# A change to a kernel

A Trainium2 kernel in raw Bass. Each change is traced through the code before it is run; then its result is given, and at the end why.

## The inputs

From the reference program:

~~~python
kernel_name = 'mk_metaformer_d1_conv_nhwc256_r2_ea769a'
~~~

The reference program's inputs, by name, type and shape:

~~~text
x: float32 [4, 64, 64, 128]
L0_conv_Wr: float32 [128, 32]
L0_conv_br: float32 [32]
L0_conv_gamma: float32 [32]
L0_conv_beta: float32 [32]
L0_conv_mean: float32 [32]
L0_conv_var: float32 [32]
L0_conv_Ws: float32 [32, 144]
L0_conv_bs: float32 [144]
L0_conv_Wi: float32 [128, 128]
L0_conv_bi: float32 [128]
L0_ffn_W_gat: float32 [128, 16]
L0_ffn_att_src: float32 [4, 4]
L0_ffn_att_dst: float32 [4, 4]
L0_ffn_b_gat: float32 [16]
L0_ffn_ln_gamma: float32 [16]
L0_ffn_ln_beta: float32 [16]
L0_ffn_W1: float32 [4, 128, 256]
L0_ffn_b1: float32 [4, 256]
L0_ffn_W2: float32 [4, 256, 128]
L0_ffn_b2: float32 [4, 128]
L0_ffn_edge_index: int32 [2, 524288]
~~~

## The kernel

This version passes the check below. Parts that the changes do not touch are left out, as marked.

~~~python
from contextlib import ExitStack
import concourse.bass as bass
from concourse import mybir
F32 = mybir.dt.float32
BF16 = mybir.dt.bfloat16
I32 = mybir.dt.int32
ALU = mybir.AluOpType
ACT = mybir.ActivationFunctionType
AX = mybir.AxisListType
P = 128
NB, NY, NX, C = 4, 64, 64, 128
M = NB * NY * NX
PAIRS = NB // 2
TILES = M // P
EDGES = 524288
COLS = EDGES // P
LOG_E, LOG_C = 19, 12
SRC_BITS = 14
SINK = M
KEY_BASE = 2 * M
DROPPED = 4 * M
KK, GROUPS = 9, 16
TAPS = KK * C
CR = 32
HEADS, EXPERTS, HID = 4, 4, 256
HE = HEADS * EXPERTS
ROW = HE + HEADS
NODE = ROW + HEADS
ST = 2 * HEADS + HE
QUARTER = COLS // 4
QUARTERS = (0, 2, 1, 3)
T = 64
MIN_STEPS = 3
MOST_SHARED = 6
BIG = 1.0e30
ROWS = 4
CHUNKS = NY // ROWS
TOK = ROWS * P
LV = 64
SKIP = float(1 << 20)
TR, FA = True, False
def some(n):
    return not isinstance(n, int) or n > 0
def metaformer_block(nc, x, Wr, br, gamma, beta, mean, var, Ws, bs, Wi, bi,
# ... lines 45 to 47 left out
    with ctx:
        def sb(name, shape, dt=F32, where=ctx):
            return where.enter_context(nc.sbuf_tensor("sb_" + name, shape, dt))
        def dram(name, shape, dt=F32):
            return nc.dram_tensor("scr_" + name, shape, dt, kind="Internal").ap()
        def sem(name):
            return ctx.enter_context(nc.semaphore(name))
# ... lines 55 to 64 left out
        tails_d = dram("tails", [P, ST])
# ... lines 66 to 72 left out
        partf = sb("partf", [P, 1])
# ... lines 74 to 102 left out
        edge_i = sb("edge_i", [P, 10], I32)
        edge_f = sb("edge_f", [P, 12])
        adst0 = sb("adst0", [P, HEADS])
        endf = sb("endf", [P, 1])
        keyb = sb("keyb", [P, 1 + 2 * T], I32)
        bank = [ctx.enter_context(nc.psum_tensor(f"bank{i}", [P, 512], F32)) for i in range(8)]
# ... lines 109 to 151 left out
        state = sb("state", [P, 2, T + 1, ST])
# ... lines 153 to 155 left out
        fixs = sb("fixs", [P, ST])
# ... lines 157 to 180 left out
        def sems(names):
            return [sem(n) for n in names.split()]
# ... lines 183 to 205 left out
        dch_in, dch_used, rows_in, state_out, tnT_back, y_out = (
            sems(f"{n}0 {n}1") for n in ("dch_in", "dch_used", "rows_in", "state_out", "tnT_back", "y_out"))
# ... lines 208 to 219 left out
        def pair_rows(t, q, i2, c):
            return t[2 * q + i2, ds(c * ROWS, ROWS), :, :].rearrange("r x f -> x r f")
        def by_tile(t, i):
            return t.rearrange("(q a y x) -> q y a x", q=PAIRS, a=2, x=NX)[i]
# ... lines 224 to 228 left out
        def over(row, n, where=1):
            v = row.unsqueeze(where)
            shape = list(v.shape)
            shape[where] = n
            return v.to_broadcast(shape)
        def sort_plan():
            steps, before = LOG_C * (LOG_C - 1) // 2 + 1 + LOG_C, []
            for k in range(LOG_C + 1, LOG_E + 1):
                before.append(steps % 2)
                steps += 1 + k - LOG_C
                before.append(steps % 2)
                steps += 1 + LOG_C
            return before, steps % 2
        key_before, key_at_end = sort_plan()
        sorted_keys = key_bufs[key_at_end]
        def params():
            col = [(bn[:, k:k + 1], v.unsqueeze(1)) for k, v in enumerate((br, gamma, beta, mean, var))]
            return col + [
                (wr[:, :], Wr), (ws[0:CR, :], Ws), (ws[CR:CR + 1, :], bs.unsqueeze(0)), (wi[:, :], Wi),
                (wgat[:, 0:HE], W_gat),
                (att[:, 0], att_src.rearrange("h e -> (h e)").partition_broadcast(P)),
                (att[:, 1], att_dst.rearrange("h e -> (h e)").partition_broadcast(P)),
            ] + [(bi3[j:j + 1, j * C:(j + 1) * C], bi.unsqueeze(0)) for j in range(3)]
        def late_params():
            return ([(gat_p[:, k], v.partition_broadcast(P)) for k, v in enumerate((b_gat, ln_gamma, ln_beta))]
                    + [(w1[:, e], W1[e]) for e in range(EXPERTS)]
                    + [(w2[:, e], W2[e].rearrange("(a p) f -> p a f", a=2)) for e in range(EXPERTS)]
                    + [(b2r[:, :], b2.rearrange("e f -> (e f)").unsqueeze(0))]
                    + [(b1c[:, e], b1[e].rearrange("(a p) -> p a", a=2)) for e in range(EXPERTS)])
        def more(i, n):
            return not isinstance(i, int) or i + n < PAIRS * CHUNKS
        def after(q, c, n):
            if isinstance(c, int) and c + n >= CHUNKS:
                return q + 1, c + n - CHUNKS
            return q, c + n
# ... lines 264 to 277 left out
        def halves(ap, g):
            return ap.rearrange("p (h d l) -> p h d l", d=2, l=1 << g)
        block = ctx.enter_context(nc.Block())
        @block.sync
        def _(sp):
            def put(to, of, s):
                sp.dma_start(to, of).then_inc(s, 16)
# ... lines 285 to 290 left out
            def load_xa(q, c, u):
                for i2 in (0, 1):
                    put(xa[i2::2, u], pair_rows(x_v, q, i2, c), xa_in[u])
            def load_xb(q, c, u):
                for i2 in (0, 1):
                    put(xb[i2::2, u], pair_rows(x_v, q, i2, c), xb_in[u])
# ... lines 297 to 330 left out
            def store_nodes(q):
                sp.wait_ge(node_ready, CHUNKS * (q + 1))
                for i2 in (0, 1):
                    b = (2 * q + i2) * NY * NX
                    part_of = node[i2::2, q * NY:(q + 1) * NY]
                    put(node_d[b:b + NY * NX].rearrange("(y x) f -> x y f", x=NX),
                        part_of[:, :, 0:ROW], node_stored)
                    put(adst_d[b:b + NY * NX].rearrange("(y x) f -> x y f", x=NX),
                        part_of[:, :, ROW:NODE], node_stored)
# ... lines 340 to 361 left out
            turn_ends(1)
            steps = sp.value_load(cnti[0:1, 0:1], min_val=MIN_STEPS, max_val=COLS // (2 * T))
            sp.wait_ge(border_found, 48)
            put(borders_d, edge_i[:, 0:2], border_stored)
            sp.wait_ge(border_stored, 16)
            with nc.allow_non_contiguous_dma(reason="one key per run"):
                put(chk[0:1, 0:2], borders_d.rearrange("p a -> a p").unsqueeze(0), border_loaded)
            sp.wait_ge(node_stored, 16 * 8)
            put(last_row[:, :], node_d[M - 1].partition_broadcast(P), late_loaded)
            with nc.allow_non_contiguous_dma(reason="columns of a few numbers"):
                for to, of in late_params():
                    put(to, of, late_loaded)
            sp.wait_ge(adst0_loaded, 16)
            sp.wait_ge(starts_scattered, 16 * TILES)
            put(starts_runs[:, 0], adst0[:, :], first_stored)
            sp.wait_ge(first_stored, 16)
            def edge_step(k):
                for u in (0, 1):
                    if some(k):
                        sp.wait_ge(dch_used[u], k)
                    put(dch[:, u], starts_runs[:, ds((2 * k + u) * T, T)], dch_in[u])
                for u in (0, 1):
                    sp.wait_ge(state_ready, 2 * k + u + 1)
                    put(state_runs[:, ds((2 * k + u) * T, T)], state[:, u, 1:], state_out[u])
            edge_step(0)
            with sp.Fori(1, steps) as k:
                edge_step(k)
            for u in (0, 1):
                sp.wait_ge(state_out[u], 16 * steps)
            put(tails_d, state[:, 1, T], tails_stored)
            sp.wait_ge(tails_stored, 16)
            put(tails, tails_d.unsqueeze(0), tails_loaded)
            sp.wait_ge(chain_ready, 1)
            put(chain_d.unsqueeze(0), chx, chain_stored)
            sp.wait_ge(chain_stored, 16)
            put(cprev[:, :], chain_d[0:P], cprev_loaded)
            for u in (0, 1):
                sp.wait_ge(y_out[u], 16 * PAIRS * CHUNKS // 2)
            for b in range(4):
                put(hid_y[:, b], y_d[b], tokens_in[b])
                put(x2_in[:, b], x2_d[b], tokens_in[b])
            def store_step(q, c4, b):
                g, turn = CHUNKS * q + 4 * c4 + b, CHUNKS // 4 * q + c4
                sp.wait_ge(mixed, g + 1)
                for i2 in (0, 1):
                    put(pair_rows(out_v, q, i2, 4 * c4 + b),
                        x2_in[i2::2, b].rearrange("p (r f) -> p r f", f=C), out_stored[b])
                if more(g, 4):
                    put(hid_y[:, b], y_d[ds(g + 4, 1)].squeeze(0), tokens_in[b])
                    sp.wait_ge(out_stored[b], 32 * (turn + 1))
                    put(x2_in[:, b], x2_d[ds(g + 4, 1)].squeeze(0), tokens_in[b])
# ... lines 413 to 421 left out
        def _(pool):
# ... lines 423 to 446 left out
            def gather(to, table, index, s, bound=None):
                kw = {} if bound is None else dict(bounds_check=bound, oob_is_err=False)
                pool.indirect_dma_start(to, None, table, bass.IndirectOffsetOnAxis(ap=index, axis=0),
                                        **kw).then_inc(s, 16)
            def scatter(table, index, of, s, bound):
                pool.indirect_dma_start(table, bass.IndirectOffsetOnAxis(ap=index, axis=0), of, None,
                                        bounds_check=bound, oob_is_err=False).then_inc(s, 16)
# ... lines 454 to 465 left out
            one_key = keys_d.bitcast(I32).unsqueeze(1)
            gather(edge_i[:, 0:1], step_rows, keys_at[:, :], border_found)
            gather(edge_i[:, 1:2], one_key, border_at[:, 0:1], border_found)
            gather(edge_i[:, 2:3], one_key, border_at[:, 1:2], border_found, EDGES - 1)
            pool.wait_ge(grid_ready, 1)
            pool.wait_ge(zeros_stored, 16 * zeros)
            for t in range(TILES):
                if t % ROWS == 0:
                    pool.wait_ge(node_ready, t // ROWS + 1)
                scatter(starts_d, posi[:, 1, t:t + 1], node[:, t, ROW:NODE], starts_scattered, EDGES - 1)
            pool.wait_ge(consts_made, 6)
            pool.wait_ge(border_ready, 1)
            pool.wait_ge(node_stored, 16 * 8)
            gather(adst0[:, :], adst_d, edge_i[:, 6:7], adst0_loaded)
            gather(endf[:, :], ends_d[0].unsqueeze(1), edge_i[:, 8:9], end_found)
            steps = pool.value_load(cnti[0:1, 0:1], min_val=MIN_STEPS, max_val=COLS // (2 * T))
            with pool.Fori(0, steps) as k:
                for u in (0, 1):
                    pool.wait_ge(sources_ready, 2 * k + u + 1)
                    pool.tensor_tensor(step_i[:, u], srcs[:, u], no_offset[:, :], ALU.add)
                    pool.drain()
                    if u == 1:
                        gather(keyb[:, 1:], step_rows, keys_at[:, :], keys_in)
                    for j in range(T):
                        gather(rows_g[:, u, j], node_d, step_i[:, u, j:j + 1], rows_in[u])
            pool.wait_ge(end_found, 16)
            pool.wait_ge(fix_placed, 1)
            pool.wait_ge(cprev_loaded, 16)
            gather(fixs[:, :], state_d, edge_i[:, 7:8], fix_got, EDGES - 1)
            pool.wait_ge(fix_ready, 1)
            scatter(state_d, edge_i[:, 7:8], fixo[:, :], fix_stored, EDGES - 1)
            pool.wait_ge(fix_stored, 16)
            pool.wait_ge(agg_cleared, 1)
            for t in range(TILES):
                gather(agg[:, t], state_d, posi[:, 0, t:t + 1], agg_got[t // (TILES // 2)], EDGES - 1)
        @block.tensor
        def _(pe):
            pe.wait_ge(consts_made, 5)
            for n in range(2 * (LOG_E - LOG_C)):
                src = key_bufs[key_before[n]]
                for i, b in enumerate(2 * quarter + h for quarter in QUARTERS for h in (0, 1)):
                    if i % 2 == 0:
                        pe.wait_ge(phase_sorted, 4 * n + i // 2 + 1)
                    for m in range(4):
                        last = pe.transpose(bank[b][:, m * P:(m + 1) * P],
                                            src[:, (4 * b + m) * P:(4 * b + m + 1) * P], ident[:, :])
                    last.then_inc(flipped, 1)
            pe.wait_ge(params_loaded, 16 * len(params()))
            pe.wait_ge(bn_ready, 2)
            pe.wait_ge(bias_placed, 16 * 6)
            def turn_conv(i, u):
                pe.wait_ge(normed1, i + 1)
                if some(i):
                    pe.wait_ge(xnT_ready, i)
                for r in range(ROWS):
                    last = pe.transpose(bank[0][:, r * P:(r + 1) * P], xn[:, u, r], ident[:, :])
                last.then_inc(turned1, 1)
# ... lines 523 to 544 left out
            def turn_tokens(i):
                pe.wait_ge(normed2, i + 1)
                if some(i):
                    pe.wait_ge(tnT_ready, i)
                for r in range(ROWS):
                    last = pe.transpose(bank[6][:, r * P:(r + 1) * P], tn[:, r], ident[:, :])
                last.then_inc(turned2, 1)
            def node_products(i, u):
                pe.wait_ge(tnT_ready, i + 1)
                if some(i):
                    pe.wait_ge(node_ready, i)
                for r in range(ROWS):
                    last = pe.matmul(bank[7][:, r * NODE:(r + 1) * NODE], tnT[:, u, r * P:(r + 1) * P],
                                     wgat[:, :], start=TR, stop=TR)
                last.then_inc(node_psum, 1)
            def chunk_products(q, c2, u):
                i = CHUNKS * q + 2 * c2 + u
                if some(i):
                    turn_tokens(i - 1)
                if more(i, 2):
                    turn_conv(i + 2, u)
                if some(i):
                    node_products(i - 1, 1 - u)
                if more(i, 2):
                    conv_products(i + 2, u)
# ... lines 570 to 572 left out
            def turn_ends(k):
                pe.wait_ge(ends_ordered, k + 1)
                pe.wait_ge(node_ready, PAIRS * CHUNKS if k else 2 * ends_turn - 1)
                for a in (0, 1):
                    last = pe.transpose(bank[7][:, (2 + a) * P:(3 + a) * P], endO[:, a], ident[:, :])
                last.then_inc(ends_turned, 1)
                pe.wait_ge(ends_taken, k + 1)
# ... lines 580 to 615 left out
        def _(act):
# ... lines 617 to 639 left out
            def first_root(i):
                act.wait_ge(stats1, i + 1)
                act.activation(sd[:, 0], mv[:, 0, :, 1], ACT.Sqrt, bias=eps[:, 0:1]).then_inc(root1, 1)
            def take_conv(i, u):
                act.wait_ge(turned1, i + 1)
                if some(i - 1):
                    act.wait_ge(w_psum, i - 1)
                act.activation(xnT[:, u, :, 2:P + 2], bank[0][:, :].rearrange("p (r t) -> p r t", t=P),
                               ACT.Copy).then_inc(xnT_ready, 1)
# ... lines 649 to 661 left out
            def weight_copies(i, u):
                act.wait_ge(w_psum, i + 1)
                if some(i - 1):
                    act.wait_ge(conv_done, i - 1)
                for b in (0, 1):
                    last = act.activation(wv[:, u, 2 * b:2 * b + 2].rearrange("p r k -> p (r k)"),
                                          bank[2 + b][:, 0:2 * KK * GROUPS], ACT.Copy)
                last.then_inc(w_ready, 1)
            def second_root(i):
                act.wait_ge(conv_done, i + 1)
                act.activation(sd[:, 1], mv[:, 1, :, 1], ACT.Sqrt, bias=eps[:, 1:2]).then_inc(root2, 1)
            def take_tokens(i, u, turn):
                act.wait_ge(turned2, i + 1)
                if some(i - 1):
                    act.wait_ge(node_psum, i - 1)
                if some(turn):
                    act.wait_ge(tnT_out[u], 16 * turn)
                act.activation(tnT[:, u], bank[6][:, :], ACT.Copy).then_inc(tnT_ready, 1)
            def node_copies(i):
                act.wait_ge(node_psum, i + 1)
                act.activation(node[:, ds(ROWS * i, ROWS)].rearrange("p r f -> p (r f)"),
                               bank[7][:, 0:ROWS * NODE], ACT.Copy).then_inc(node_ready, 1)
# ... lines 684 to 704 left out
            def take_ends(k):
                act.wait_ge(ends_turned, k + 1)
                act.activation(endG[:, 2 * k:2 * k + 2].rearrange("p a t -> p (a t)"),
                               bank[7][:, 2 * P:4 * P], ACT.Copy).then_inc(ends_taken, 1)
# ... lines 709 to 735 left out
            def edge_exponentials(k, u):
                act.wait_ge(scored, 2 * k + u + 1)
                act.activation(ex[:, :, :, :], ex[:, :, :, :], ACT.Exp).then_inc(weighed, 1)
            steps = act.value_load(cnti[0:1, 0:1], min_val=MIN_STEPS, max_val=COLS // (2 * T))
            shared = act.value_load(cnti[0:1, 2:3], min_val=MIN_STEPS - 1, max_val=MOST_SHARED)
            for g in range(4):
# ... lines 742 to 750 left out
            with act.Fori(2 * past_first + 4, PAIRS * CHUNKS // 2) as g2:
                for v in (0, 1):
                    expert_copies(2 * g2 + v, v, g2)
            with act.Fori(shared, steps) as k:
                for u in (0, 1):
                    edge_exponentials(k, u)
# ... lines 757 to 771 left out
        def _(dve):
            flush = dve.drain
            dve.wait_ge(consts_made, 5)
            for k in range(LOG_E - LOG_C):
                dve.tensor_scalar(sign_i[:, k:k + 1], part[:, :], k, 1,
                                  ALU.logical_shift_right, ALU.bitwise_and)
            dve.tensor_copy(partf[:, :], part[:, :])
            for k, v in enumerate((1e-6, 1e-5, 1e-3)):
                dve.memset(eps[:, k:k + 1], v)
            dve.memset(zero[:, :], 0.0)
            dve.memset(keyb[:, 0:1], 0)
            dve.memset(edge_i[:, 2:3], 0).then_inc(prev_zero, 1)
            for k in (0, 1):
                dve.tensor_scalar(target[:, k], target[:, k], SRC_BITS, None, ALU.logical_shift_left)
            flush()
            dve.tensor_scalar(signs[:, :], sign_i[:, :], -2.0, 1.0, ALU.mult, ALU.add).then_inc(small_ready, 1)
            dve.wait_ge(dst_loaded, 16)
            dve.wait_ge(src_loaded, 16)
            dst, src = key_bufs[0].bitcast(I32), key_bufs[1].bitcast(I32)
            cls, gone = tmp_a.bitcast(I32), tmp_b.bitcast(I32)
            dve.tensor_scalar(src, src, 0, M - 1, ALU.max, ALU.min)
            dve.tensor_scalar(gone, dst, M, DROPPED, ALU.is_ge, ALU.mult)
            flush()
            dve.tensor_scalar(dst, dst, M, None, ALU.min)
            dve.tensor_scalar(cls, src, M - 1, SINK, ALU.is_ge, ALU.mult)
            flush()
            dve.scalar_tensor_tensor(out=dst, in0=dst, scalar=KEY_BASE, in1=cls, op0=ALU.add, op1=ALU.add)
            flush()
            dve.tensor_tensor(dst, dst, gone, ALU.max)
            flush()
            dve.tensor_scalar(dst, dst, SRC_BITS, None, ALU.logical_shift_left)
            flush()
            dve.tensor_tensor(dst, dst, src, ALU.bitwise_or)
            flush()
            bufs = list(key_bufs)
            def compare(cmp_bit, dir_bit, quarter=None):
                a, b = bufs
                if quarter is not None and cmp_bit < LOG_C - 1:
                    a, b = (z[:, quarter * QUARTER:(quarter + 1) * QUARTER] for z in (a, b))
                if dir_bit is None:
                    va, vb = halves(a, cmp_bit), halves(b, cmp_bit)
                    if quarter is not None and cmp_bit == LOG_C - 1:
                        va, vb = (z[:, :, :, quarter * QUARTER:(quarter + 1) * QUARTER] for z in (va, vb))
                    dve.tensor_tensor(vb[:, :, 0], va[:, :, 0], va[:, :, 1], ALU.min)
                    last = dve.tensor_tensor(vb[:, :, 1], va[:, :, 0], va[:, :, 1], ALU.max)
                else:
                    cut = dict(d=2, m=1 << (dir_bit - 1 - cmp_bit), c=2, l=1 << cmp_bit)
                    va, vb = (z.rearrange("p (h d m c l) -> p h d m c l", **cut) for z in (a, b))
                    for d in (0, 1):
                        for c in (0, 1):
                            last = dve.tensor_tensor(vb[:, :, d, :, c], va[:, :, d, :, 0], va[:, :, d, :, 1],
                                                     ALU.min if c == d else ALU.max)
                return last
            def merge(bits, dir_bit):
                for j in bits[:-1]:
                    compare(j, dir_bit)
                    bufs.reverse()
                    flush()
                for quarter in QUARTERS:
                    compare(bits[-1], dir_bit, quarter).then_inc(phase_sorted, 1)
                bufs.reverse()
# ... lines 833 to 880 left out
            for k in range(3):
                last = dve.tensor_copy(bi_parts[k], left)
                flush()
                if k < 2:
                    dve.tensor_tensor(bi_left, left, bi_parts[k], ALU.subtract)
                    left = bi_left
                    flush()
# ... lines 888 to 896 left out
            dve.tensor_tensor(bn[:, 5:6], bn[:, 5:6], bn[:, 1:2], ALU.mult)
            dve.tensor_tensor(bn[:, 6:7], bn[:, 0:1], bn[:, 3:4], ALU.subtract)
            flush()
            dve.tensor_tensor(bn[:, 6:7], bn[:, 6:7], bn[:, 5:6], ALU.mult)
# ... lines 901 to 904 left out
            def first_level(k, first, end, space):
                tg = target[:, k].bitcast(F32)
                n = space.shape[1] // P
                v = space.rearrange("p (c s) -> p c s", s=P)
                for c in range(first, end, n):
                    dve.tensor_tensor(v, over(samples[:, :], n), over(tg[:, c:c + n], P, 2), ALU.is_lt)
                    flush()
                    dve.tensor_reduce(rank1[:, k, c:c + n], v, AX.X, ALU.add)
                    flush()
                dve.tensor_scalar(rank1[:, k, first:end], rank1[:, k, first:end], float(P - 1), None, ALU.min)
                flush()
                return dve.tensor_copy(row1[:, k, first:end], rank1[:, k, first:end])
            first_level(0, 0, P, found[:, :]).then_inc(ranked, 1)
            def rank(n):
# ... lines 919 to 922 left out
                dve.wait_ge(rows_found[h], 16 * P // 2 * (n // 2 + 1))
                dve.tensor_tensor(v, v, over(tg, LV, 2), ALU.is_lt)
                flush()
                dve.tensor_reduce(rank2[:, k, cols], v, AX.X, ALU.add)
                flush()
                if level == 0:
                    dve.tensor_scalar(rank2[:, k, cols], rank2[:, k, cols], float(LV - 1), None, ALU.min)
                    flush()
                    dve.scalar_tensor_tensor(out=rank1[:, k, cols], in0=rank1[:, k, cols], scalar=float(LV),
# ... lines 932 to 945 left out
            def sums(k, rows):
                for r in range(ROWS):
                    dve.bn_stats(stats[:, k, r], rows[:, r])
            def moments(k, done):
                for r in range(ROWS):
                    last = dve.bn_aggr(mv[:, k, r], stats[:, k, r])
                last.then_inc(done, 1)
            def inverse(k, i):
                dve.wait_ge((root1, root2)[k], i + 1)
                dve.reciprocal(rstd[:, k], sd[:, k])
            def first_norm(i, u):
                if some(i - 1):
                    dve.wait_ge(turned1, i - 1)
                for r in range(ROWS):
                    last = dve.tensor_scalar(xn[:, u, r], xa[:, u, r], mv[:, 0, r, 0:1],
                                             rstd[:, 0, r:r + 1], ALU.subtract, ALU.mult)
                last.then_inc(normed1, 1)
            def second_norm(i, u):
                if some(i):
                    dve.wait_ge(turned2, i)
                for r in range(ROWS):
                    last = dve.tensor_scalar(tn[:, r], xb[:, u, r], mv[:, 1, r, 0:1],
                                             rstd[:, 1, r:r + 1], ALU.subtract, ALU.mult)
                last.then_inc(normed2, 1)
            def products(c, u, r):
                patch = xi[:, ds((ROWS * c + r) * 3 * C, TAPS)]
                dve.tensor_tensor(prod[:, r % 2 * TAPS:(r % 2 + 1) * TAPS].rearrange("p (g f k) -> p g f k", g=GROUPS, k=KK),
                                  patch.rearrange("p (g f k) -> p g f k", g=GROUPS, k=KK),
                                  over(wv[:, u, r].rearrange("p (g k) -> p g k", k=KK), C // GROUPS, 2),
                                  ALU.mult)
            def reduction(r):
                dve.tensor_reduce(inv[:, r], prod[:, r % 2 * TAPS:(r % 2 + 1) * TAPS].rearrange("p (o k) -> p o k", k=KK),
                                  AX.X, ALU.add)
            def conv_step(q, c2, u):
# ... lines 980 to 1013 left out
                moments(1, conv_done)
            def c_(k):
                return cnt[:, k:k + 1]
            def order_ends(k):
                dve.wait_ge(ends_loaded, 16 * (5 + 4 * k))
                for a in (0, 1):
                    last = dve.tensor_copy(endO[:, a].rearrange("p (x a) -> p a x", a=2),
                                           endT[:, a].rearrange("p (a x) -> p a x", a=2))
                last.then_inc(ends_ordered, 1)
            def new_sources(k, u):
                if u == 0:
                    dve.wait_ge(keys_in, 16 * (k + 1))
                dve.tensor_scalar(srcs[:, u], keyb[:, 1 + u * T:1 + (u + 1) * T], M - 1, None, ALU.bitwise_and)
                dve.tensor_scalar(clsi[:, :], keyb[:, u * T:1 + (u + 1) * T], SRC_BITS, None, ALU.logical_shift_right)
                if u == 1:
                    dve.tensor_copy(keyb[:, 0:1], keyb[:, 2 * T:])
                    dve.tensor_scalar(keys_at[:, :], keys_at[:, :], 1, None, ALU.add)
                flush()
                dve.tensor_tensor(same[:, u], clsi[:, 1:], clsi[:, :T], ALU.is_equal)
                flush()
                dve.tensor_scalar(reset[:, u], same[:, u], -1.0, BIG, ALU.add, ALU.mult).then_inc(sources_ready, 1)
            def e_(k):
                return edge_f[:, k:k + 1]
            def borders():
                dve.wait_ge(border_found, 48)
                dve.tensor_scalar(edge_i[:, 3:6], edge_i[:, 0:3], SRC_BITS, None, ALU.logical_shift_right)
                flush()
                dve.tensor_scalar(edge_f[:, 0:3], edge_i[:, 3:6], float(-KEY_BASE), None, ALU.add)
                flush()
                dve.tensor_scalar(edge_i[:, 8:9], e_(0), 1.0, float(M), ALU.add, ALU.min)
                dve.tensor_scalar(edge_i[:, 6:7], e_(0), float(M - 1), None, ALU.min).then_inc(border_ready, 1)
            def find_positions():
                dve.wait_ge(ends_taken, 1)
# ... lines 1047 to 1050 left out
                flush()
                dve.scalar_tensor_tensor(out=c_(3), in0=c_(2), scalar=per_step, in1=c_(0), op0=ALU.mult, op1=ALU.is_lt)
                flush()
                dve.tensor_tensor(c_(2), c_(2), c_(3), ALU.add)
                flush()
                dve.tensor_scalar(c_(4), c_(2), 1.0, per_step, ALU.subtract, ALU.mult)
                flush()
                dve.tensor_tensor(c_(3), c_(4), c_(0), ALU.is_ge)
                flush()
                dve.tensor_tensor(c_(2), c_(2), c_(3), ALU.subtract)
                flush()
                dve.tensor_scalar(c_(2), c_(2), float(MIN_STEPS), None, ALU.max)
                flush()
                dve.tensor_scalar(c_(4), c_(2), float(2 * T), None, ALU.mult)
                flush()
                dve.tensor_scalar(c_(5), c_(4), -1.0, float(COLS), ALU.mult, ALU.add)
                dve.reciprocal(c_(6), c_(4))
                dve.tensor_copy(cnti[:, 0:1], c_(2))
                dve.tensor_scalar(cnti[:, 2:3], c_(2), float(MOST_SHARED + 1), -1.0, ALU.min, ALU.add)
                dve.tensor_scalar(cnti[:, 3:4], c_(2), float(MOST_SHARED + 1), -2.0, ALU.min, ALU.add)
                dve.tensor_scalar(keys_at[:, :], partf[:, :], c_(2), None, ALU.mult)
                dve.tensor_scalar(border_f[:, 0:1], partf[:, :], 1.0, c_(4), ALU.add, ALU.mult)
                dve.tensor_scalar(border_f[:, 1:2], partf[:, :], c_(4), None, ALU.mult)
                dve.tensor_scalar(c_(7), partf[:, :], 0.0, SKIP, ALU.is_equal, ALU.mult)
                flush()
                dve.tensor_scalar(border_at[:, 0:1], border_f[:, 0:1], -1.0, None, ALU.add)
                dve.scalar_tensor_tensor(out=border_at[:, 1:2], in0=border_f[:, 1:2], scalar=-1.0, in1=c_(7),
                                         op0=ALU.add, op1=ALU.add).then_inc(counted, 1)
                dve.tensor_tensor(nonempty[:, 0], endG[:, 0], endG[:, 1], ALU.is_gt)
                dve.tensor_scalar(pos[:, 0], endG[:, 0], 1.0, None, ALU.subtract)
                dve.tensor_copy(pos[:, 1], endG[:, 1])
                flush()
                dve.tensor_scalar(quoi[:, :], pos[:, :], c_(6), None, ALU.mult)
                flush()
                dve.tensor_copy(quo[:, :], quoi[:, :])
                flush()
                dve.scalar_tensor_tensor(out=fit[:, :], in0=quo[:, :], scalar=c_(4), in1=pos[:, :], op0=ALU.mult, op1=ALU.is_gt)
                flush()
                dve.tensor_tensor(quo[:, :], quo[:, :], fit[:, :], ALU.subtract)
                flush()
                dve.tensor_scalar(fit[:, :], quo[:, :], 1.0, c_(4), ALU.add, ALU.mult)
                flush()
                dve.tensor_tensor(fit[:, :], fit[:, :], pos[:, :], ALU.is_le)
                flush()
                dve.tensor_tensor(quo[:, :], quo[:, :], fit[:, :], ALU.add)
                flush()
                dve.scalar_tensor_tensor(out=pos[:, :], in0=quo[:, :], scalar=c_(5), in1=pos[:, :], op0=ALU.mult, op1=ALU.add)
                flush()
                dve.scalar_tensor_tensor(out=pos[:, :], in0=pos[:, :], scalar=-SKIP,
                                         in1=over(nonempty[:, 0], 2), op0=ALU.add, op1=ALU.mult)
                flush()
                dve.tensor_scalar(posi[:, :], pos[:, :], SKIP, None, ALU.add).then_inc(grid_ready, 1)
            for i in range(3):
                dve.wait_ge(xa_in[i % 2], 32 * (i // 2 + 1))
# ... lines 1105 to 1134 left out
            dve.wait_ge(border_loaded, 16)
            dve.tensor_scalar(chk[:, :], chk[:, :], SRC_BITS, None, ALU.logical_shift_right)
            flush()
            dve.tensor_copy(chf[:, 0:2], chk[:, :])
            def heads(v):
                return v.rearrange("p t (h e) -> p t h e", e=EXPERTS)
# ... lines 1141 to 1145 left out
            dve.wait_ge(ends_taken, 2)
            dve.tensor_tensor(n_sink, endG[:, 2], endG[:, 3], ALU.subtract)
            flush()
            for k in (0, 1):
                dve.scalar_tensor_tensor(out=hx[:, k], in0=hx[:, k], scalar=0.2, in1=hx[:, k],
                                         op0=ALU.mult, op1=ALU.max)
            dve.tensor_scalar(lone, n_sink, 0.0, -BIG, ALU.is_equal, ALU.mult)
            flush()
            dve.tensor_tensor(hx[:, 1], hx[:, 1], over(lone, HEADS, 2), ALU.add)
            flush()
            dve.tensor_tensor(hx[:, 2], hx[:, 0], hx[:, 1], ALU.max)
            flush()
            for k in (0, 1):
                last = dve.tensor_tensor(hx[:, k], hx[:, k], hx[:, 2], ALU.subtract)
            last.then_inc(own_scored, 1)
            dve.wait_ge(own_weighed, 1)
            dve.tensor_tensor(hx[:, 1], hx[:, 1], over(n_sink, HEADS, 2), ALU.mult)
            dve.tensor_tensor(heads(wide[:, 0]), heads(h_all), over(hx[:, 0], EXPERTS, 3), ALU.mult)
            dve.wait_ge(node_stored, 16 * 8)
            dve.wait_ge(starts_scattered, 16 * TILES)
            dve.tensor_copy(a_src, hx[:, 2])
            flush()
            dve.tensor_tensor(heads(wide[:, 1]), heads(over(last_row[:, 0:HE], TILES)),
                              over(hx[:, 1], EXPERTS, 3), ALU.mult)
            dve.tensor_tensor(a_dst, hx[:, 0], hx[:, 1], ALU.add)
            flush()
            dve.tensor_tensor(h_all, wide[:, 0], wide[:, 1], ALU.add)
            dve.memset(df[:, T], 0.0)
            dve.memset(state[:, 1, T, 0:HEADS], -BIG)
            dve.memset(state[:, 1, T, HEADS:ST], 0.0)
            flush()
            steps = dve.value_load(cnti[0:1, 0:1], min_val=MIN_STEPS, max_val=COLS // (2 * T))
            def edge_scans(k):
                for u in (0, 1):
                    dve.tensor_copy(df[:, 0], df[:, T])
                    if some(k):
                        dve.wait_ge(state_out[u], 16 * k)
                    dve.tensor_copy(state[:, u, 0], state[:, 1 - u, T])
                    flush()
                    dve.wait_ge(dch_in[u], 16 * (k + 1))
                    for h in range(HEADS):
                        last = dve.tensor_tensor_scan(df[:, 1:, h], same[:, u], dch[:, u, :, h],
                                                      df[:, 0, h:h + 1], ALU.mult, ALU.add)
                    last.then_inc(dch_used[u], 1)
                    flush()
                    dve.wait_ge(rows_in[u], 16 * T * (k + 1))
                    dve.tensor_tensor(score[:, :, :], rows_g[:, u, :, HE:ROW], df[:, 1:], ALU.add)
                    flush()
                    dve.scalar_tensor_tensor(out=score[:, :, :], in0=score[:, :, :], scalar=0.2,
                                             in1=score[:, :, :], op0=ALU.mult, op1=ALU.max)
                    flush()
                    for h in range(HEADS):
                        dve.tensor_tensor_scan(state[:, u, 1:, h], reset[:, u], score[:, :, h],
                                               state[:, u, 0, h:h + 1], ALU.add, ALU.max)
                    flush()
                    dve.tensor_tensor(ex[:, :, 0], state[:, u, 0:T, 0:HEADS], state[:, u, 1:, 0:HEADS], ALU.subtract)
                    dve.tensor_tensor(ex[:, :, 1], score[:, :, :], state[:, u, 1:, 0:HEADS], ALU.subtract)
                    flush()
                    dve.tensor_tensor(ex[:, :, 0], ex[:, :, 0], over(reset[:, u], HEADS, 2),
                                      ALU.add).then_inc(scored, 1)
                    dve.wait_ge(weighed, 2 * k + u + 1)
                    dve.tensor_tensor(pv[:, :, :].rearrange("p t (h e) -> p t h e", e=EXPERTS),
                                      rows_g[:, u, :, 0:HE].rearrange("p t (h e) -> p t h e", e=EXPERTS),
                                      over(ex[:, :, 1], EXPERTS, 3), ALU.mult)
                    flush()
                    for h in range(HEADS):
                        for e in range(-1, EXPERTS):
                            f = HEADS + h if e < 0 else 2 * HEADS + EXPERTS * h + e
                            new = ex[:, :, 1, h] if e < 0 else pv[:, :, EXPERTS * h + e]
                            last = dve.tensor_tensor_scan(state[:, u, 1:, f], ex[:, :, 0, h], new,
                                                          state[:, u, 0, f:f + 1], ALU.mult, ALU.add)
                    last.then_inc(state_ready, 1)
                    flush()
                    new_sources(k + 1, u)
            edge_scans(0)
            with dve.Fori(1, steps) as k:
                edge_scans(k)
            dve.tensor_tensor(chf[:, 2], chf[:, 0], chf[:, 1], ALU.is_equal)
            dve.memset(chf[:, 3, 0:1], 0.0)
            dve.tensor_tensor(chf[:, 3, 1:], chf[:, 0, 1:], chf[:, 1, :P - 1], ALU.is_equal)
            flush()
            dve.tensor_tensor(chf[:, 2], chf[:, 2], chf[:, 3], ALU.mult)
            flush()
            dve.tensor_scalar(chf[:, 4], chf[:, 2], -1.0, BIG, ALU.add, ALU.mult)
            dve.wait_ge(tails_loaded, 16)
            dve.memset(chx[:, 0, 0:HEADS], -BIG)
            dve.memset(chx[:, 0, HEADS:ST], 0.0)
            flush()
            for h in range(HEADS):
                dve.tensor_tensor_scan(chx[:, 1:, h], chf[:, 4], tails[:, :, h], chx[:, 0, h:h + 1],
                                       ALU.add, ALU.max)
            flush()
            dve.tensor_tensor(che[:, :, 0], chx[:, 0:P, 0:HEADS], chx[:, 1:, 0:HEADS], ALU.subtract)
            dve.tensor_tensor(che[:, :, 1], tails[:, :, 0:HEADS], chx[:, 1:, 0:HEADS], ALU.subtract)
            flush()
            dve.tensor_tensor(che[:, :, 0], che[:, :, 0], over(chf[:, 4], HEADS, 2), ALU.add).then_inc(chain_scored, 1)
            dve.wait_ge(chain_weighed, 1)
            dve.tensor_tensor(chp[:, :, 0:HEADS], tails[:, :, HEADS:2 * HEADS], che[:, :, 1], ALU.mult)
            dve.tensor_tensor(chp[:, :, HEADS:].rearrange("p t (h e) -> p t h e", e=EXPERTS),
                              tails[:, :, 2 * HEADS:].rearrange("p t (h e) -> p t h e", e=EXPERTS),
                              over(che[:, :, 1], EXPERTS, 3), ALU.mult)
            flush()
            for h in range(HEADS):
                for e in range(-1, EXPERTS):
                    f = HEADS + h if e < 0 else 2 * HEADS + EXPERTS * h + e
                    last = dve.tensor_tensor_scan(chx[:, 1:, f], che[:, :, 0, h], chp[:, :, f - HEADS],
                                                  chx[:, 0, f:f + 1], ALU.mult, ALU.add)
            last.then_inc(chain_ready, 1)
            dve.memset(fixs[:, :], 0.0)
            dve.wait_ge(end_found, 16)
            dve.tensor_scalar(e_(3), endf[:, :], 1.0, None, ALU.subtract)
            dve.tensor_tensor(e_(4), e_(0), e_(2), ALU.is_equal)
            dve.tensor_scalar(e_(5), e_(0), float(M), None, ALU.is_lt)
            dve.tensor_scalar(e_(6), partf[:, :], 1.0, c_(4), ALU.add, ALU.mult)
            dve.tensor_scalar(e_(7), partf[:, :], c_(5), None, ALU.mult)
            flush()
            dve.tensor_tensor(e_(4), e_(4), e_(5), ALU.mult)
            dve.tensor_tensor(e_(6), e_(3), e_(6), ALU.is_lt)
            dve.scalar_tensor_tensor(out=e_(7), in0=e_(3), scalar=-SKIP, in1=e_(7), op0=ALU.add, op1=ALU.add)
            flush()
            dve.tensor_tensor(e_(4), e_(4), e_(6), ALU.mult)
            flush()
            dve.tensor_tensor(e_(7), e_(7), e_(4), ALU.mult)
            flush()
            dve.tensor_scalar(edge_i[:, 7:8], e_(7), SKIP, None, ALU.add).then_inc(fix_placed, 1)
            dve.memset(agg[:, :, 0:HEADS], -BIG)
            dve.memset(agg[:, :, HEADS:ST], 0.0).then_inc(agg_cleared, 1)
            dve.wait_ge(fix_got, 16)
            dve.wait_ge(cprev_loaded, 16)
            dve.tensor_tensor(fixo[:, 0:HEADS], cprev[:, 0:HEADS], fixs[:, 0:HEADS], ALU.max)
            flush()
            dve.tensor_tensor(fixe[:, 0], cprev[:, 0:HEADS], fixo[:, 0:HEADS], ALU.subtract)
            dve.tensor_tensor(fixe[:, 1], fixs[:, 0:HEADS], fixo[:, 0:HEADS], ALU.subtract).then_inc(fix_scored, 1)
            dve.wait_ge(fix_weighed, 1)
            for z, a in ((cprev, 0), (fixs, 1)):
                dve.tensor_tensor(z[:, HEADS:2 * HEADS], z[:, HEADS:2 * HEADS], fixe[:, a], ALU.mult)
                dve.tensor_tensor(z[:, 2 * HEADS:].rearrange("p (h e) -> p h e", e=EXPERTS),
                                  z[:, 2 * HEADS:].rearrange("p (h e) -> p h e", e=EXPERTS),
                                  over(fixe[:, a], EXPERTS, 2), ALU.mult)
            flush()
            dve.tensor_tensor(fixo[:, HEADS:], cprev[:, HEADS:], fixs[:, HEADS:], ALU.add).then_inc(fix_ready, 1)
            def route(q):
                t = slice(q * TILES // 2, (q + 1) * TILES // 2)
                n = TILES // 2
                w0, w1_, f0, f1 = wide[:, 0, t], wide[:, 1, t], one4[:, 0, t], one4[:, 1, t]
                a_, b_, top, den, own = (hx[:, k, t] for k in range(5))
                dve.wait_ge(agg_got[q], 16 * n)
                dve.tensor_tensor(top, agg[:, t, 0:HEADS], node[:, t, HE:ROW], ALU.max)
                flush()
                dve.tensor_tensor(a_, agg[:, t, 0:HEADS], top, ALU.subtract)
                dve.tensor_tensor(b_, node[:, t, HE:ROW], top, ALU.subtract).then_inc(joined, 1)
                dve.wait_ge(join_weighed, q + 1)
                dve.tensor_tensor(den, a_, agg[:, t, HEADS:2 * HEADS], ALU.mult)
# ... lines 1299 to 1314 left out
                flush()
                dve.tensor_tensor(w0, w0, over(f0, HE, 2), ALU.subtract)
                flush()
                dve.tensor_tensor(w1_, w0, w0, ALU.mult)
# ... lines 1319 to 1334 left out
                def pick(scores, best, chosen, taken):
                    dve.tensor_reduce(best, scores, AX.X, ALU.max)
                    dve.memset(taken, 1.0)
                    flush()
                    dve.tensor_tensor(chosen, scores, over(best, EXPERTS, 2), ALU.is_equal)
                    flush()
                    for e in range(EXPERTS):
                        dve.tensor_tensor(chosen[:, :, e], chosen[:, :, e], taken, ALU.mult)
                        flush()
                        if e < EXPERTS - 1:
                            dve.tensor_tensor(taken, taken, chosen[:, :, e], ALU.subtract)
                            flush()
                f2, f3 = one4[:, 2, t], one4[:, 3, t]
# ... lines 1348 to 1350 left out
                pick(a_, f0, top, f2)
                dve.tensor_tensor(f0, f0, f1, ALU.subtract).then_inc(top_ready, 1)
                dve.wait_ge(top_weighed, q + 1)
                dve.tensor_scalar(f2, f1, 1.0, None, ALU.add)
# ... lines 1355 to 1364 left out
            def mix(g, b, turn):
                dve.wait_ge(tokens_in[b], 32 * (turn + 1))
                for e in range(EXPERTS):
                    for r in range(ROWS):
                        acc = x2_in[:, b, r * C:(r + 1) * C]
                        last = dve.scalar_tensor_tensor(
                            out=acc, in0=hid_y[:, b, (r * EXPERTS + e) * C:(r * EXPERTS + e + 1) * C],
                            scalar=gate[:, ds(ROWS * g + r, 1), e], in1=acc, op0=ALU.mult, op1=ALU.add)
                    if e < EXPERTS - 1:
                        flush()
                last.then_inc(mixed, 1)
# ... lines 1376 to 1380 left out
_NAMES = ['x', 'L0_conv_Wr', 'L0_conv_br', 'L0_conv_gamma', 'L0_conv_beta', 'L0_conv_mean',
# ... lines 1382 to 1385 left out
def kernel(**inputs):
# ... lines 1387 to 1391 left out
    for name in _NAMES:
        a = np.ascontiguousarray(inputs[name])
        arrays[f"in_{name}"] = a
        args.append(nc.dram_tensor(f"in_{name}", a.shape, mybir.dt.from_np(a.dtype),
                                   kind="ExternalInput").ap())
    out = nc.dram_tensor("out_x", (NB, NY, NX, C), F32, kind="ExternalOutput").ap()
# ... lines 1398 to 1401 left out
~~~

## The check

Each version is built for the chip and then run in the instruction-level simulator with its race detector on. The run must end, and the outputs must be finite and agree with the reference within bounds. A version can fail by a data race, a semaphore race, a deadlock, NaN or inf, wrong values, a read of memory that it has not written, or a refusal by the build. The simulator fills memory that was never written with NaN and refuses most reads of bytes that still belong to an earlier tile.

## Change 1, to the kernel above

~~~diff
--- before.py
+++ after.py
@@ -386,9 +386,9 @@
             edge_step(0)
             with sp.Fori(1, steps) as k:
                 edge_step(k)
+            put(tails_d, state[:, 1, T], tails_stored)
             for u in (0, 1):
                 sp.wait_ge(state_out[u], 16 * steps)
-            put(tails_d, state[:, 1, T], tails_stored)
             sp.wait_ge(tails_stored, 16)
             put(tails, tails_d.unsqueeze(0), tails_loaded)
             sp.wait_ge(chain_ready, 1)
@@ -488,9 +488,9 @@
                         gather(keyb[:, 1:], step_rows, keys_at[:, :], keys_in)
                     for j in range(T):
                         gather(rows_g[:, u, j], node_d, step_i[:, u, j:j + 1], rows_in[u])
+            pool.wait_ge(tails_loaded, 16)
             pool.wait_ge(end_found, 16)
             pool.wait_ge(fix_placed, 1)
-            pool.wait_ge(cprev_loaded, 16)
             gather(fixs[:, :], state_d, edge_i[:, 7:8], fix_got, EDGES - 1)
             pool.wait_ge(fix_ready, 1)
             scatter(state_d, edge_i[:, 7:8], fixo[:, :], fix_stored, EDGES - 1)
@@ -799,9 +799,8 @@
             flush()
             dve.tensor_tensor(dst, dst, gone, ALU.max)
             flush()
-            dve.tensor_scalar(dst, dst, SRC_BITS, None, ALU.logical_shift_left)
-            flush()
-            dve.tensor_tensor(dst, dst, src, ALU.bitwise_or)
+            dve.scalar_tensor_tensor(out=dst, in0=dst, scalar=SRC_BITS, in1=src,
+                                     op0=ALU.logical_shift_left, op1=ALU.bitwise_or)
             flush()
             bufs = list(key_bufs)
             def compare(cmp_bit, dir_bit, quarter=None):
@@ -1174,6 +1173,24 @@
             dve.memset(state[:, 1, T, 0:HEADS], -BIG)
             dve.memset(state[:, 1, T, HEADS:ST], 0.0)
             flush()
+            dve.memset(fixs[:, :], 0.0)
+            dve.wait_ge(end_found, 16)
+            dve.tensor_scalar(e_(3), endf[:, :], 1.0, None, ALU.subtract)
+            dve.tensor_tensor(e_(4), e_(0), e_(2), ALU.is_equal)
+            dve.tensor_scalar(e_(5), e_(0), float(M), None, ALU.is_lt)
+            dve.tensor_scalar(e_(6), partf[:, :], 1.0, c_(4), ALU.add, ALU.mult)
+            dve.tensor_scalar(e_(7), partf[:, :], c_(5), None, ALU.mult)
+            flush()
+            dve.tensor_tensor(e_(4), e_(4), e_(5), ALU.mult)
+            dve.tensor_tensor(e_(6), e_(3), e_(6), ALU.is_lt)
+            dve.scalar_tensor_tensor(out=e_(7), in0=e_(3), scalar=-SKIP, in1=e_(7), op0=ALU.add, op1=ALU.add)
+            flush()
+            dve.tensor_tensor(e_(4), e_(4), e_(6), ALU.mult)
+            flush()
+            dve.tensor_tensor(e_(7), e_(7), e_(4), ALU.mult)
+            flush()
+            dve.tensor_scalar(edge_i[:, 7:8], e_(7), SKIP, None, ALU.add).then_inc(fix_placed, 1)
+            flush()
             steps = dve.value_load(cnti[0:1, 0:1], min_val=MIN_STEPS, max_val=COLS // (2 * T))
             def edge_scans(k):
                 for u in (0, 1):
@@ -1251,23 +1268,7 @@
                     last = dve.tensor_tensor_scan(chx[:, 1:, f], che[:, :, 0, h], chp[:, :, f - HEADS],
                                                   chx[:, 0, f:f + 1], ALU.mult, ALU.add)
             last.then_inc(chain_ready, 1)
-            dve.memset(fixs[:, :], 0.0)
-            dve.wait_ge(end_found, 16)
-            dve.tensor_scalar(e_(3), endf[:, :], 1.0, None, ALU.subtract)
-            dve.tensor_tensor(e_(4), e_(0), e_(2), ALU.is_equal)
-            dve.tensor_scalar(e_(5), e_(0), float(M), None, ALU.is_lt)
-            dve.tensor_scalar(e_(6), partf[:, :], 1.0, c_(4), ALU.add, ALU.mult)
-            dve.tensor_scalar(e_(7), partf[:, :], c_(5), None, ALU.mult)
-            flush()
-            dve.tensor_tensor(e_(4), e_(4), e_(5), ALU.mult)
-            dve.tensor_tensor(e_(6), e_(3), e_(6), ALU.is_lt)
-            dve.scalar_tensor_tensor(out=e_(7), in0=e_(3), scalar=-SKIP, in1=e_(7), op0=ALU.add, op1=ALU.add)
-            flush()
-            dve.tensor_tensor(e_(4), e_(4), e_(6), ALU.mult)
-            flush()
-            dve.tensor_tensor(e_(7), e_(7), e_(4), ALU.mult)
-            flush()
-            dve.tensor_scalar(edge_i[:, 7:8], e_(7), SKIP, None, ALU.add).then_inc(fix_placed, 1)
+            flush()
             dve.memset(agg[:, :, 0:HEADS], -BIG)
             dve.memset(agg[:, :, HEADS:ST], 0.0).then_inc(agg_cleared, 1)
             dve.wait_ge(fix_got, 16)
~~~

### Trace

1. Hunks in order.
 - Sync queue: `put(tails_d, state[:, 1, T], tails_stored)` moves above the two `state_out` waits.
 - Pool: `wait_ge(cprev_loaded, 16)` goes, and `wait_ge(tails_loaded, 16)` comes ahead of the `fixs` gather.
 - DVE: shift and or on `dst` become one `scalar_tensor_tensor`.
 - DVE: the block writing `fixs`, `edge_f` 3..7, `edge_i[:, 7:8]` and `fix_placed` moves ahead of `edge_scans(0)`, with a trailing flush.
 - DVE: the old place keeps one `flush()` before the `agg` memsets.

2. Is `state[:, 1, T]` final when the moved put is issued? In `edge_step(k)`, u=1, the queue waits `state_ready >= 2*k + 2`. k=0 needs 2, k=1 needs 4, and the last k=steps-1 needs 2*steps. That increment sits on the last scan of `state[:, u, 1:, f]`, after the flushed max scans. In the last trip, DVE also runs `new_sources(steps, u)`, which writes `srcs`, `clsi`, `keyb`, `keys_at`, `same` and `reset`, not `state`. The state-store DMAs in flight only read `state`; two readers do not conflict. `tails_d` has no other printed writer.

3. Can two DMAs now confuse a wait? `tails_stored` has one put (16) and one wait at 16; `state_out[u]` is a different semaphore, still waited at `16 * steps`. The `tails` load is issued after both waits, as before.

4. Does Pool's gather from `state_d` still follow every store? The sync queue passes `state_out[0]` and `state_out[1]` at 16*steps, then `tails_stored`, then issues the load that raises `tails_loaded`. Full counts mean landed data, as the Trainium skill's DMA page states. Pool at `tails_loaded >= 16` is therefore behind all `state_d` stores. DVE also waits on that semaphore, but nobody clears it.

5. What did the removed `cprev_loaded` wait protect? Pool touches neither `cprev` nor `chain_d`. The scatter of `fixo` waits `fix_ready`, which DVE raises after `fix_got` and its own `cprev_loaded`. The gather may overlap the chain scans, which use `chx`, `che`, `chp`, `chf` and `tails`, while `fixs` is its own tensor in the printed allocation.

6. Can the moved `dve.wait_ge(end_found, 16)` deadlock? Pool issues the `endf` gather before its Fori, after `grid_ready`, the scatters, `border_ready` and `node_stored`. DVE has already waited `starts_scattered` at 16*TILES and `node_stored` at 128, and `borders()` must have run for Pool to reach that point; nothing between the scatters and the gather needs a later DVE instruction. The sync queue's `adst0_loaded` wait does not hold Pool. No cycle.

7. Operands of the moved block: `e_(0)` and `e_(2)` come from `edge_f[:, 0:3]`, flushed in `borders()`. `c_(4)` and `c_(5)` come from `find_positions`, long flushed. `partf` is early. Writes go to columns 3..7 and to `edge_i` column 7; the earlier gathers index columns 6 and 8, and the border store reads 0:2. Within the block each dependent level keeps its flush. `edge_scans` uses none of these columns, so values survive to the gather.

8. Does the gather into `fixs` race the memset? The memset precedes `fix_placed` with flushes between, and Pool waits `fix_placed >= 1`. Skipped rows stay 0. `fixs` is its own tensor in the printed allocation; whether its bytes reuse an earlier scope's is among the lines left out, though its declared neighbour `state` is already written at this same point.

9. `agg` memsets: the removed waits ahead of them are only `end_found`, now satisfied earlier, and the flush after the chain scans stays. `agg_cleared` still precedes the `agg` gathers.

10. Fused key: per element, (dst << 14) | src. dst is at most DROPPED = 65536 = 2^16, giving 2^30, inside int32. src is clamped to M-1 = 16383, 14 bits. In-place output covers the same positions as in0. `dst`, `gone` and `src` are flushed before, and one flush follows before `compare`. Both operations are bit operations, so no float pass cuts the key.

11. Is the immediate right? In raw-bit mode the skill's DVE operand page says an immediate is a raw 32-bit pattern; 14.0 stored as fp32 would shift by over 32 and give 0, leaving keys equal to src only. The passing `tensor_scalar` shifts take an integer immediate. For `scalar_tensor_tensor`, only arithmetic uses with `KEY_BASE` and floats are printed, so its encoding of an int under a shift is not shown. No printed line proves a fault; this remains the principal risk.

12. Weighing: the semaphore moves all close. The riskiest memory access is the earlier `fixs` gather, closed by `pool.wait_ge(tails_loaded, 16)` behind the `state_out` waits. Remaining doubt is the fused shift immediate, which would give wrong values or a build refusal. The forecast is a pass.

Verdict before the run: it passes the check (chance of passing: 72 in 100).

### Result

The version passed the check.

## Why change 1 passed

A near version failed with a data race:

~~~text
RaceCondition: Single-core race (core 0)
WRITE(sb_agg) without proper synchronization with prior op READ(sb_agg) which is DVE instruction #2828, but this WRITE is only synchronized with DVE instructions through #2827.
Prior Instruction I-10311 : DVE TensorScalarPtr out=[dt.float32@sb_late_set+3100:[[6656, 1], [24, 128]]] in=[dt.float32@sb_pv_set:[[1024, 1], [8, 128]], dt.float32@sb_late_set+3076:[[6656, 1], [1, 1]], dt.float32@sb_agg_set:[[3072, 1], [20, 128]]] op0=AluOpType.mult reverse0=False op1=AluOpType.add reverse1=False apply_transpose=False is_tensor_scalar_addr=False is_scalar_tensor_tensor=True is_tensor_tensor_scan=True negate_second_output=False 
[cut]
~~~

From that version to this one:

~~~diff
--- before.py
+++ after.py
@@ -388,4 +388,6 @@
                 edge_step(k)
             put(tails_d, state[:, 1, T], tails_stored)
+            for u in (0, 1):
+                sp.wait_ge(state_out[u], 16 * steps)
             sp.wait_ge(tails_stored, 16)
             put(tails, tails_d.unsqueeze(0), tails_loaded)
@@ -487,6 +489,5 @@
                     for j in range(T):
                         gather(rows_g[:, u, j], node_d, step_i[:, u, j:j + 1], rows_in[u])
-            for u in (0, 1):
-                pool.wait_ge(state_out[u], 16 * steps)
+            pool.wait_ge(tails_loaded, 16)
             pool.wait_ge(end_found, 16)
             pool.wait_ge(fix_placed, 1)
@@ -1268,4 +1269,5 @@
                                                   chx[:, 0, f:f + 1], ALU.mult, ALU.add)
             last.then_inc(chain_ready, 1)
+            flush()
             dve.memset(agg[:, :, 0:HEADS], -BIG)
             dve.memset(agg[:, :, HEADS:ST], 0.0).then_inc(agg_cleared, 1)
~~~

The weakest place is where the fix block left. In the kernel before the change, the last chain scan was followed by `memset(fixs)`, the wait on `end_found`, edge arithmetic and several `flush()` calls, and only then by `dve.memset(agg[:, :, 0:HEADS], -BIG)`. Moving the block took all those flushes away.

They mattered because `chp` shares bytes with `agg`. The near version's message shows it: I-10311 is a scan with an operand `sb_agg_set:[[3072, 1], [20, 128]]`. Rows of 20 numbers match `chp`, read by the last chain scans (ST less HEADS), and the output rows of 24 match `chx`. The write to `sb_agg` was ordered only through DVE instruction #2827, while the read was #2828. The declarations are not printed, so the pairing with `chp` is likely from the shapes.

The new `flush()` after `last.then_inc(chain_ready, 1)` drains the scans before the memsets. The rule, that a DVE write over bytes an earlier DVE instruction reads needs a drain or wait, comes from the message. The skill page speaks only of read-after-write on one engine, so the chip's behaviour here is not run.

The store waits close separately: `tails` is loaded only after both `state_out` waits, and Pool waits for `tails_loaded`.

The trace in hindsight. The forecast was right, but the deciding risk was only brushed. Step 9 named the right flush without the reason: it never saw that `chp` lies in the bytes of `agg`. Step 9 is false in "the flush after the chain scans stays", as is step 1 in "keeps one `flush()`": the diff adds that line, and before it the first flush came inside the moved block. Step 9 counted removed waits and left out the removed flushes.

Steps 2 to 4 hold on recount. Step 6 leans on the unprinted call of `borders()`, and step 8 left the placement of `fixs` open. The result settles, for the simulator, that the fused shift takes its integer scalar and that the early write of `fixs` is harmless.

To carry over. When a block is moved out from between two DVE instructions, list the drains that leave with it, and check whether the instructions now adjacent touch shared bytes under different names, as the scans' `chp` and the `agg` memsets likely do here.
